# A change to a kernel

A Trainium2 kernel in raw Bass. Each change is traced through the code before it is run; then its result is given, and at the end why.

## The inputs

From the reference program:

~~~python
kernel_name = 'mk_gnn_preln_d2_gnn_r8_db41d7'
~~~

The reference program's inputs, by name, type and shape:

~~~text
x: float32 [6250, 256]
src: int32 [100000]
dst: int32 [100000]
edge_type_16: int32 [100000]
L0_gnn_Wf: float32 [16, 256, 256]
L0_gnn_Wb: float32 [16, 256, 256]
L0_gnn_loop_weight: float32 [256, 256]
L0_gnn_forward_bias: float32 [256]
L0_gnn_backward_bias: float32 [256]
L0_gnn_self_bias: float32 [256]
L1_gnn_W: float32 [256, 256]
L1_gnn_att_src: float32 [8, 32]
L1_gnn_att_dst: float32 [8, 32]
L1_gnn_bias: float32 [256]
~~~

## The kernel

This version passes the check below. Parts that the changes do not touch are left out, as marked.

~~~python
from contextlib import ExitStack
import concourse.bass as bass
from concourse import mybir
F32 = mybir.dt.float32
F16 = mybir.dt.float16
BF16 = mybir.dt.bfloat16
I16 = mybir.dt.int16
I32 = mybir.dt.int32
ALU = mybir.AluOpType
ACT = mybir.ActivationFunctionType
AX = mybir.AxisListType
P = 128
EPS = 1e-05
SLOPE = 0.2
BIG = 1e30
TINY = 1e-30
LOGN = 17
COLS = 1 << (LOGN - 7)
MINOR = 17
LOW = (1 << MINOR) - 1
INFKEY = float.fromhex("0x1.03fffep127")
NOWHERE = 1000.0
class Link:
    def __init__(self, eng, sem):
        self.eng, self.sem, self.base, self.k = eng, sem, 0, 0
    def loop(self, i, per):
        self.start, self.per = self.base + self.k, per
        self.base = self.start + i * per
        self.k = 0
    def end_loop(self, n):
        assert self.k == self.per, (self.k, self.per)
        self.base, self.k = self.start + n * self.per, 0
    def settle(self):
        self.eng.wait_ge(self.sem, self.base + self.k)
    def __call__(self, ins, wait=True):
        ins.then_inc(self.sem, 1)
        self.k += 1
        if wait:
            self.eng.wait_ge(self.sem, self.base + self.k)
class SortPlan:
    TURNS = 2 * (LOGN - 7) + 1
# ... lines 42 to 64 left out
    def turns(self, b):
        out = []
        for s in range(2):
            before = sum(self.turns_at[s][:b])
            out += [(s, before + i) for i in range(self.turns_at[s][b])]
        return out
def build(nc, x, src, dst, typ, wf, wb, wloop, bf, bb, bself, w1, att_src, att_dst, b1, out):
    N, D = x.shape
    H, F_HEAD = att_src.shape
    R = wf.shape[0]
    E = src.shape[0]
    NB = -(-N // P)
    EP = next(p for p in range(P, 0, -1) if E % p == 0)
    EW = E // EP
    assert EW + NB <= COLS and N * R <= LOW and N <= (1 << (MINOR - 4)) and R <= 16
    T = -(-(E // P + NB) // 32) * 32
    assert T <= COLS
    HALF = 8
    TQ = T // 16
    IT2 = T // 16
    HALVES = T // HALF
    DA = D + 1
    F1 = F_HEAD + 1
    DH = H * F1
    SEG = 3 * P + 2
    HT = H * 17
    NBATCH = T // 16
    CH = 7
    assert NB % CH == 0
    NCH = NB // CH
    OB = 8
    OG = (NB - 1) // OB
    GR = R // 2
    plan = SortPlan(NB)
    NSEG = -(-T // P)
    TURNS = plan.TURNS
    with ExitStack() as ctx:
        def sb(name, shape, dt):
            return ctx.enter_context(nc.sbuf_tensor(name, shape, dt))
        def sem(name):
            return ctx.enter_context(nc.semaphore(name))
# ... lines 106 to 122 left out
        bank = [ctx.enter_context(nc.psum_tensor(f"bank{i}", [P, 512], F32)) for i in range(8)]
# ... lines 124 to 126 left out
        turn_sign = sb("turn_sign", [P, 1], F32)
        ident32 = sb("ident32", [P, P], F32)
        ones32 = sb("ones32", [P, P], F32)
        thresholds = sb("thresholds", [P, NB + 1], F32)
# ... lines 131 to 133 left out
        ARENA = 4 * NB * DH
        at_rows = ARENA
        carve = carver("arena", ARENA + 4 * 16 * DH + 4 * 16 * P)
        accf, _ = carve(0, [NB * DA], F32)
        acch, _ = carve(0, [NB * DH], F32)
# ... lines 139 to 159 left out
        WSIZE = 4 * NB * DA
# ... lines 161 to 164 left out
        accb, _ = wcarve(0, [NB * DA], F32)
# ... lines 166 to 215 left out
        def scratch(name, shape):
            return nc.dram_tensor(name, shape, F32, kind="Internal").ap()
# ... lines 218 to 220 left out
        segd = nc.dram_tensor("segd", (T, SEG), BF16, kind="Internal").ap()
        locd = nc.dram_tensor("locd", (T, P), F16, kind="Internal").ap()
# ... lines 223 to 283 left out
        look_copied = sem("look_copied")
# ... lines 285 to 292 left out
        score_ready = sem("score_ready")
# ... lines 294 to 307 left out
        RING = 16
        full_rows = (NB - 1) * P
        TURN_BANK = 4
        def load_blocks(engine, s, t):
            return nc.values_load_multi_w_load_instructions(
                sblk[s][0:1, bass.ds(t, HALF)], engines=[engine], min_val=0, max_val=NB - 1,
                skip_runtime_bounds_check_because="made by a minimum with NB - 1 of a block of a node or more")[1]
# ... lines 315 to 319 left out
            def load_x(c):
                b0, b1_ = c * CH, (c + 1) * CH
                if c == NCH - 1:
                    b1_ -= 1
                sp.dma_start(x_all[:, b0:b1_, :], x[b0 * P:b1_ * P, :].rearrange("(b p) d -> p b d", p=P)).then_inc(x_in[c], 16)
# ... lines 325 to 340 left out
            def table_rows(s, it):
                rows_of = table[s].rearrange("(n r) d -> n (r d)", r=R)
                for j in range(4):
                    sp.wait_ge(rel_copied, 8 * (s * NB + it) + 2 * (j + 1))
                    sp.dma_start(rows_of[bass.ds(it * P, P), j * 4 * D:(j + 1) * 4 * D], stage[:, j % 2, :]).then_inc(stage_out[j % 2], 16)
# ... lines 346 to 367 left out
            def load_hT(it):
                sp.wait_ge(hT_again, it + 1)
                sp.dma_start(xin[:, :], hTd[bass.ds(it * P, P), :]).then_inc(hT_in, 16)
# ... lines 371 to 382 left out
            def load_batch(it, p):
                n = 2 * it + p
                sp.wait_ge(ohT_ready, n + 1)
                sp.dma_start(loc_row[:, p, :], locd.rearrange("t e -> (t e)")[bass.ds(n * 16 * P, 16 * P)].partition_broadcast(P)).then_inc(loc_in[p], 16)
                sp.wait_ge(old_ready, n + 1)
                sp.dma_start(seg[:, p, :], segd[bass.ds(n * 16, 16), :].unsqueeze(1).to_broadcast([16, H, SEG])).then_inc(seg_in[p], 16)
                sp.dma_start(chain[0:1, p, :].rearrange("p (k h j) -> p k h j", k=2, j=17),
                             chaind[bass.ds(n, 1), :, :].unsqueeze(2).to_broadcast([1, 2, H, 17])).then_inc(seg_in[p], 16)
                sp.dma_start(cont[0:1, p, :], contd[:, bass.ds(n * 16, 17)]).then_inc(seg_in[p], 16)
# ... lines 392 to 400 left out
        NCONST = 9
        @block.gpsimd
        def _(pool):
            link = Link(pool, consts)
            link(pool.memset(ident32[:, :], 0.0))
            link(pool.affine_select(out=ident32[:, :], in_=ident32[:, :], compare_op=ALU.not_equal, fill=1.0, base=0, pattern=[[-1, P]], channel_multiplier=1))
            link(pool.iota(iota_row[:, :], pattern=[[1, P]], base=0, channel_multiplier=0, allow_small_or_imprecise_dtypes=True))
            link(pool.iota(iota_p[:, :], pattern=[[0, 1]], base=0, channel_multiplier=1))
            link(pool.iota(iota_pf[:, :], pattern=[[0, 1]], base=0, channel_multiplier=1, allow_small_or_imprecise_dtypes=True))
            link(pool.iota(thresholds[:, :], pattern=[[-1, NB + 1]], base=0, channel_multiplier=0, allow_small_or_imprecise_dtypes=True))
            link(pool.iota(pad_key[:, :], pattern=[[1, NB]], base=1, channel_multiplier=0))
            link(pool.memset(ones32[:, :], 1.0))
# ... lines 413 to 454 left out
                    for q in range(4):
                        pool.wait_ge(summed, 16 * n + 4 * q + 4)
                        pool.sem_inc(pace, 1)
                        for u in range(4 * q, 4 * q + 4):
                            pool.indirect_dma_start(ring[j % 2][:, u, :], None, gtab,
                                                    bass.IndirectOffsetOnAxis(idxst[:, j, u:u + 1], 0)).then_inc(fetched[j % 2][q], 16)
        @block.scalar
        def _(act):
            def deviations(c):
                act.wait_ge(var_ready, c + 1)
                nc.scalar.activation(rstd[:, c * CH:(c + 1) * CH], mv[:, c * CH:(c + 1) * CH, 1], ACT.Sqrt, bias=eps[:, 0:1]).then_inc(std_ready, 1)
            def features(b):
                act.wait_ge(xT_psum, b + 1)
                if b >= 2:
                    act.wait_ge(hT_out, 16 * (b - 1))
                nc.scalar.activation(hT[:, b % 2, :, :], bank[0][:, 0:2 * P].rearrange("p (c n) -> p c n", n=P), ACT.Relu).then_inc(hT_ready, 1)
            def take_relation(b, g):
                if g % 2 == 0 and 4 * b + g // 2 >= 2:
                    act.wait_ge(stage_out[g // 2 % 2], 16 * (2 * b + g // 4))
                act.wait_ge(rel_psum, 8 * b + g + 1)
                nc.scalar.copy(stage[:, g // 2 % 2, (g % 2) * 2 * D:(g % 2 + 1) * 2 * D], bank[6 + g % 2][:, :]).then_inc(rel_copied, 1)
            def take_turn(s, i):
                n = s * TURNS + i
                for h in range(2):
                    act.wait_ge(turned, 2 * n + h + 1)
                    nc.scalar.copy(keys[plan.taken[i]][:, h * 512:(h + 1) * 512], bank[TURN_BANK + h][:, :]).then_inc(turn_back, 1)
            def signs_of_blocks(k):
                if k:
                    act.wait_ge(hist_signs, k)
                else:
                    act.wait_ge(blk_ready, 2)
                nc.scalar.activation(junk_act[0:EP, 0:EW], blk16[1][0:EP, :], ACT.Sign, bias=thresholds[0:EP, k:k + 1],
                                     accum_out=count[1][0:EP, k:k + 1]).then_inc(hist_signs, 1)
            def take_segments(c):
                act.wait_ge(gid_T, c + 1)
                if c >= 2:
                    act.wait_ge(seg_ready, c - 1)
                    act.wait_ge(loc_out_done, 16 * (c - 1))
                n = min(P, T - c * P)
                nc.scalar.copy(xin[0:n, (c % 2) * P:(c % 2 + 1) * P], bank[2][0:n, 0:P]).then_inc(gid_copied, 1)
                nc.scalar.copy(loc_out[0:n, c % 2, :], bank[2][0:n, P:2 * P]).then_inc(loc_copied, 1)
            act.wait_ge(consts, NCONST)
            deviations(0)
            features(0)
            h0, h1 = plan.hist[1]
            per = -(-NB // (h1 - h0))
            for b in range(NB):
                turns = plan.turns(b)
                for g in range(GR):
                    take_relation(b, g)
                    if g == 1 and b + 1 < NB:
                        features(b + 1)
                    if g == 2 and len(turns) == 2:
                        take_turn(*turns[0])
                    if g == 3 and len(turns) == 1:
                        take_turn(*turns[0])
                    if g == 7 and len(turns) == 2:
                        take_turn(*turns[1])
                    if h0 <= b < h1 and g < per and (b - h0) * per + g < NB:
                        signs_of_blocks((b - h0) * per + g)
                    if g == 5 and 0 < b - plan.segments <= NSEG:
                        take_segments(b - plan.segments - 1)
                    if g == 4 and b % CH == 3 and b // CH + 1 < NCH:
                        deviations(b // CH + 1)
            act.sem_inc(hT_again, 1)
            with act.Fori(0, NB) as it:
                act.wait_ge(hT_in, 16 * (it + 1))
                act.wait_ge(rel_psum, 8 * (NB + it))
                nc.scalar.copy(hT[:, 0, :, :].rearrange("p c n -> p (c n)"), xin[:, :]).then_inc(hT_again, 1)
                for g in range(GR):
                    if g % 2 == 0:
                        act.wait_ge(stage_out[g // 2 % 2], 16 * (2 * (NB + it) + g // 4))
                        act.sem_inc(pace, 1)
                    act.wait_ge(rel_psum, 8 * (NB + it) + g + 1)
                    nc.scalar.copy(stage[:, g // 2 % 2, (g % 2) * 2 * D:(g % 2 + 1) * 2 * D], bank[g % 2][:, :]).then_inc(rel_copied, 1)
            for j in range(2):
                act.wait_ge(stage_out[j], 16 * 4 * NB)
            act.wait_ge(rel_psum, 16 * NB)
            nc.scalar.memzero(accb).then_inc(accb_zero, 1)
            act.wait_ge(accf_folded, 1)
            nc.scalar.memzero(acch).then_inc(acch_zero, 1)
            def relu_features(b):
                act.wait_ge(n_T, b + 1)
                if b >= 2:
                    act.wait_ge(n_psum, b - 1)
                nc.scalar.activation(hT[:, b % 2, :, :], bank[b % 2][:, 0:2 * P].rearrange("p (c n) -> p c n", n=P), ACT.Relu).then_inc(n_hT, 1)
            def take_node_rows(b):
                act.wait_ge(n_psum, b + 1)
                if b >= 2:
                    act.wait_ge(n_out[b % 2], 16 * (b // 2))
                nc.scalar.copy(adst[:, b * H:(b + 1) * H], bank[2 + b % 2][:, DH:DH + H]).then_inc(n_grow, 1)
                nc.scalar.copy(grow[b % 2], bank[2 + b % 2][:, 0:DH]).then_inc(n_grow, 1)
            for c in range(NCH):
                act.wait_ge(var_ready, NCH + c + 1)
                nc.scalar.activation(rstd[:, c * CH:(c + 1) * CH], mv[:, c * CH:(c + 1) * CH, 1], ACT.Sqrt, bias=eps[:, 0:1]).then_inc(std_ready, 1)
                for b in range(c * CH, (c + 1) * CH):
                    relu_features(b)
                    if b:
                        take_node_rows(b - 1)
            take_node_rows(NB - 1)
            def take_look_up(n):
                act.wait_ge(look_psum, n + 1)
                act.wait_ge(score_ready, n + 2)
                nc.scalar.copy(look, bank[3][:, 0:P]).then_inc(look_copied, 1)
            def take_ends(n):
                act.wait_ge(ends_T, n + 1)
                for j, to in enumerate((ends_f[0:1].rearrange("p (h j) -> p j h", j=17)[:, 1:17, :],
                                        ends_b[0:1].rearrange("p (h j) -> p j h", j=17)[:, 0:16, :])):
                    nc.scalar.copy(to, bank[1][0:1, j * P:(j + 1) * P].rearrange("p (t h) -> p t h", h=H)).then_inc(ends_copied, 1)
            def weights(n, p):
                act.wait_ge(score_ready, n + 3)
                nc.scalar.activation(ring[p].rearrange("p t (h f) -> p t h f", f=F1)[:, :, :, F_HEAD],
                                     sc.rearrange("p (t h) -> p t h", h=H), ACT.Exp).then_inc(weight_ready, 1)
                act.wait_ge(old_ready, n + 3)
                nc.scalar.activation(fac[0:1], old[0:1], ACT.Exp).then_inc(weight_ready, 1)
            def batch(n, p):
                take_look_up(n)
                take_ends(n)
                weights(n, p)
            batch(0, 0)
            with act.Fori(0, (NBATCH - 2) // 2) as it:
                batch(2 * it + 1, 1)
                batch(2 * it + 2, 0)
            batch(NBATCH - 1, 1)
        @block.tensor
        def _(pe):
            pe.wait_ge(consts, NCONST)
            pe.sem_inc(agg_done, RING)
            def turn_features(b):
                pe.wait_ge(xh_ready, b + 1)
                if b:
                    pe.wait_ge(hT_ready, b)
                for c in range(2):
                    mm = nc.tensor.transpose(bank[0][:, c * P:(c + 1) * P], xh[:, b % 2, c * P:(c + 1) * P], ident32[:, :])
                mm.then_inc(xT_psum, 1)
            def own_rows(b):
                if b:
                    pe.wait_ge(self_taken, b)
                else:
                    pe.wait_ge(w_all, 16 * 9)
                for c in range(2):
                    mm = nc.tensor.matmul(bank[1][:, 0:D], hT[:, b % 2, c, :], wl[:, c, :], start=(c == 0), stop=(c == 1))
                mm.then_inc(loop_psum, 1)
            def relation(b, g):
                n = 8 * b + g
                if b == 0:
                    pe.wait_ge(w_in[g], 16)
                if n >= 2:
                    pe.wait_ge(rel_copied, n - 1)
                for c in range(2):
                    mm = nc.tensor.matmul(bank[6 + g % 2][:, :], hT[:, b % 2, c, :], wrel[:, 2 * g:2 * g + 2, c, :], start=(c == 0), stop=(c == 1))
                mm.then_inc(rel_psum, 1)
            def turn(s, i):
                n = s * TURNS + i
                pe.wait_ge(piece_done, n + 1)
                for h in range(2):
                    for q in range(4):
                        f = (4 * h + q) * P
                        mm = nc.tensor.transpose(bank[TURN_BANK + h][:, q * P:(q + 1) * P], keys[plan.given[i]][:, f:f + P], ident32[:, :])
                    mm.then_inc(turned, 1)
            def sum_counts(s):
                pe.wait_ge(hist_ready, s + 1)
                nc.tensor.matmul(bank[2][:, 0:NB], ones32[0:EP, :], count[s][0:EP, 0:NB], start=True, stop=True).then_inc(hist_psum, 1)
            def turn_segments(c):
                if c:
                    pe.wait_ge(gid_copied, c)
                    pe.wait_ge(loc_copied, c)
                else:
                    pe.wait_ge(gid_ready, 1)
                t0, t1 = c * P, min(T, (c + 1) * P)
                for j, v in enumerate((gidn, locn)):
                    mm = nc.tensor.transpose(bank[2][0:t1 - t0, j * P:(j + 1) * P], v[:, t0:t1], ident32[:, :])
                mm.then_inc(gid_T, 1)
            turn_features(0)
            for b in range(NB):
                turns = plan.turns(b)
                pe.wait_ge(hT_ready, b + 1)
                for g in range(GR):
                    relation(b, g)
                    if g == 1:
                        if b + 1 < NB:
                            turn_features(b + 1)
                        own_rows(b)
                    if g == 2 and len(turns) == 2:
                        turn(*turns[0])
                    if g == 3 and len(turns) == 1:
                        turn(*turns[0])
                    if g == 7 and len(turns) == 2:
                        turn(*turns[1])
                    if g == 5 and 0 < b - plan.segments <= NSEG:
                        turn_segments(b - plan.segments - 1)
                for s in range(2):
                    if b == plan.hist[s][1] - 1 + s:
                        sum_counts(s)
            def relations(it, g):
                n = 8 * (NB + it) + g
                pe.wait_ge(rel_copied, n - 1)
                for c in range(2):
                    mm = nc.tensor.matmul(bank[g % 2][:, :], hT[:, 0, c, :], wrel[:, 2 * g:2 * g + 2, c, :], start=(c == 0), stop=(c == 1))
                mm.then_inc(rel_psum, 1)
            def sum_tiles(k, it, nodes):
                for u in range(16):
                    if u % HALF == 0:
                        pe.wait_ge(oh_ready, 2 * (k * IT2 + it) + u // HALF + 1)
                    pe.wait_ge(gathered[u], 16 * (k * IT2 + it + 1))
                    pe.wait_ge(acc_free, 16 * (k * IT2 + it) + u + 1)
                    nc.tensor.matmul(bank[4 + u % 4][:, 0:DA], oh[:, u, :], rows[:, u, 0:DA], start=True, stop=True).then_inc(agg_done, 1)
                    if nodes and u == 1:
                        pe.wait_ge(hT_again, it + 2)
                    if nodes and u % 2:
                        relations(it, u // 2)
            for g in range(GR):
                pe.wait_ge(w_in[g], 32)
            pe.wait_ge(rel_copied, 8 * NB)
            pe.wait_ge(self_taken, NB)
            with pe.Fori(0, NB) as it:
                sum_tiles(0, it, True)
            with pe.Fori(NB, IT2) as it:
                sum_tiles(0, it, False)
            with pe.Fori(0, IT2) as it:
                sum_tiles(1, it, False)
            def turn_node(b):
                pe.wait_ge(n_xh, b + 1)
                if b >= 2:
                    pe.wait_ge(n_hT, b - 1)
                for c in range(2):
                    mm = nc.tensor.transpose(bank[b % 2][:, c * P:(c + 1) * P], xh[:, b % 2, c * P:(c + 1) * P], ident32[:, :])
                mm.then_inc(n_T, 1)
            def node_row(b):
                pe.wait_ge(n_hT, b + 1)
                if b >= 2:
                    pe.wait_ge(n_grow, 2 * (b - 1))
                for c in range(2):
                    mm = nc.tensor.matmul(bank[2 + b % 2][:, 0:DH + H], hT[:, b % 2, c, :], w1x[:, c, :], start=(c == 0), stop=(c == 1))
                mm.then_inc(n_psum, 1)
            for b in range(NB):
                turn_node(b)
                if b:
                    node_row(b - 1)
            node_row(NB - 1)
            def look_up(n, q, blks):
                if q == 0:
                    pe.wait_ge(ohT_ready, n + 3)
                    pe.wait_ge(look_copied, n)
                for u in range(8 * q, 8 * q + 8):
                    mm = nc.tensor.matmul(bank[3][:, u * H:(u + 1) * H], ohT[:, u * P:(u + 1) * P],
                                          adst[:, bass.ds(blks[u % 8] * H, H)], start=True, stop=True)
                if q == 1:
                    mm.then_inc(look_psum, 1)
            def turn_sources(p, half):
                for q in range(4):
                    pe.wait_ge(fetched[p][q], 64 * (half + 1))
                nc.tensor.transpose(bank[0][:, 0:P], ring[p].rearrange("p t (h f) -> p t h f", f=F1)[:, :, :, F_HEAD], ident32[:, :]).then_inc(src_T, 1)
            def turn_ends(n):
                pe.wait_ge(tile_max_ready, n + 1)
                nc.tensor.transpose(bank[1][0:1, 0:P], tile_max[:, P - 1:P], ident32[:, :])
                nc.tensor.transpose(bank[1][0:1, P:2 * P], tile_max[:, 0:1], ident32[:, :]).then_inc(ends_T, 1)
            def turn_carried(n):
                pe.wait_ge(carried, n + 1)
                pe.sem_inc(pace, 1)
                nc.tensor.transpose(bank[1][:, 2 * P:2 * P + 1], in_f[0:1, :], ident32[0:1, 0:1])
                nc.tensor.transpose(bank[1][:, 2 * P + 1:2 * P + 2], in_b[0:1, :], ident32[0:1, 0:1]).then_inc(carried_T, 1)
            def turn_max(n):
                pe.wait_ge(seg_max_ready, n + 1)
                nc.tensor.transpose(bank[2][:, 0:P], seg_max, ident32[:, :]).then_inc(max_T, 1)
            def factor_of_first(n):
                pe.wait_ge(oh1_ready, 2 * n + 1)
                pe.wait_ge(fac_ready, n + 1)
                pe.sem_inc(pace, 1)
                nc.tensor.matmul(bank[2][:, P:P + H], oh[0:1, 0, :], fac[0:1, :], start=True, stop=True).then_inc(fac_psum, 1)
            def aggregate(n, p, u):
                if u % HALF == 0:
                    pe.wait_ge(oh1_ready, 2 * n + u // HALF + 1)
                if u % 4 == 0:
                    pe.wait_ge(message_ready, 4 * n + u // 4 + 1)
                pe.wait_ge(added, 16 * n + u + 1)
                nc.tensor.matmul(bank[4 + u % 4][:, 0:DH], oh[:, u, :], ring[p][:, u, :], start=True, stop=True).then_inc(summed, 1)
            def batch(n, p, half, last):
                factor_of_first(n)
                for u in range(HALF):
                    aggregate(n, p, u)
                    if not last and u in (2, 5):
                        q = (u - 2) // 3
                        look_up(n + 1, q, load_blocks(mybir.EngineType.PE, 0, (n + 1) * 16 + q * HALF))
                if not last:
                    turn_sources(1 - p, half + p)
                aggregate(n, p, 8)
                if not last:
                    turn_ends(n + 1)
                aggregate(n, p, 9)
                aggregate(n, p, 10)
                if not last:
                    turn_carried(n + 1)
                aggregate(n, p, 11)
                aggregate(n, p, 12)
                if not last:
                    turn_max(n + 1)
                for u in range(13, 16):
                    aggregate(n, p, u)
            pe.sem_inc(summed, 32)
            for q in range(2):
                look_up(0, q, load_blocks(mybir.EngineType.PE, 0, q * HALF))
            turn_sources(0, 0)
            turn_ends(0)
            turn_carried(0)
            turn_max(0)
            with pe.Fori(0, (NBATCH - 2) // 2) as it:
                for p in range(2):
                    batch(2 * it + p, p, it, False)
            batch(NBATCH - 2, 0, (NBATCH - 2) // 2, False)
            batch(NBATCH - 1, 1, (NBATCH - 2) // 2, True)
        @block.vector
        def _(dve):
            V = nc.vector
            link = Link(dve, dv)
            link(V.memset(eps[:, :], EPS), wait=False)
            link(V.memset(keys[0], INFKEY))
            for s in range(2):
                link(V.memset(sidx[s][:, T:T + 16], 0), wait=False)
            dve.wait_ge(loaded, 48)
            def compose(s):
                own, other, ty = raw[0:EP, s, :], raw[0:EP, 1 - s, :], raw[0:EP, 2, :]
                lead, key = keys_i[1][0:EP, 0:EW], keys_i[0][0:EP, 0:EW]
                link(V.tensor_scalar(lead, own, float(P), None, ALU.add), wait=False)
                link(V.scalar_tensor_tensor(key, other, 4, ty, ALU.logical_shift_left, ALU.bitwise_or))
                link(V.scalar_tensor_tensor(key, lead, MINOR, key, ALU.logical_shift_left, ALU.bitwise_or))
            def blocks(s):
                tmp = keys_i[1][0:EP, 0:EW]
                link(V.tensor_scalar(tmp, raw[0:EP, s, :], 7, None, ALU.arith_shift_right))
                V.tensor_copy(blk16[s][0:EP, :], tmp).then_inc(blk_ready, 1)
                dve.wait_ge(blk_ready, s + 1)
            for s in range(2):
                blocks(s)
            compose(0)
            dve.wait_ge(consts, NCONST)
            link(V.tensor_scalar(thresholds[:, :], thresholds[:, :], 0.5, None, ALU.add), wait=False)
            link(V.tensor_scalar(pad_key[:, :], pad_key[:, :], 24, (1 << 24) - 1, ALU.logical_shift_left, ALU.bitwise_or), wait=False)
            link(V.tensor_scalar(iota_p[:, :], iota_p[:, :], 1, None, ALU.bitwise_and))
            link(V.tensor_scalar(turn_sign[:, :], iota_p[:, :], -2.0, 1.0, ALU.mult, ALU.add))
            def statistics(c):
                dve.wait_ge(x_in[c], 32 if c == NCH - 1 else 16)
                for u in range(CH):
                    link(V.bn_stats(stats[:, u, :], x_all[:, c * CH + u, :]), wait=u == CH - 1)
                for u in range(CH):
                    link(V.bn_aggr(mvs[:, u, :], stats[:, u, :]), wait=u == CH - 1)
                V.tensor_copy(mv[:, c * CH:(c + 1) * CH, :], mvs[:, :, :]).then_inc(var_ready, 1)
                dve.wait_ge(var_ready, c + 1)
            def inverse_deviation(c):
                dve.wait_ge(std_ready, c + 1)
                link(V.reciprocal(rstd[:, c * CH:(c + 1) * CH], rstd[:, c * CH:(c + 1) * CH]))
            def normalised_x(b):
                if b >= 2:
                    dve.wait_ge(xT_psum, b - 1)
                V.tensor_scalar(xh[:, b % 2, :], x_all[:, b, :], mv[:, b, 0:1], rstd[:, b:b + 1], ALU.subtract, ALU.mult).then_inc(xh_ready, 1)
            def own_rows(b):
                dve.wait_ge(loop_psum, b + 1)
                if b == 0:
                    dve.wait_ge(w_all, 16 * 9)
                dve.wait_ge(xh_ready, b + 1)
                a = x_all[:, b, :]
                V.scalar_tensor_tensor(a, bank[1][:, 0:D], 2.0, a, ALU.mult, ALU.add).then_inc(self_taken, 1)
                dve.wait_ge(self_taken, b + 1)
                link(V.tensor_tensor(a, a, bias_rows[:, 0, :], ALU.add), wait=False)
            def count_blocks(k):
                link(V.tensor_scalar(junk_dve[0:EP, 0:EW], blk16[0][0:EP, :], float(k), None, ALU.is_equal, ALU.add,
                                     accum_out=count[0][0:EP, k:k + 1]))
            def paddings(s):
                dve.wait_ge(hist_psum, s + 1)
                link(V.tensor_scalar(npad[:, :], bank[2][:, 0:NB], -0.5 if s else -1.0, None, ALU.mult))
                link(V.tensor_scalar(npad[:, :], npad[:, :], P - 1, None, ALU.bitwise_and))
                fill = keys[0][:, EW:EW + NB]
                link(V.tensor_scalar(fill, npad[:, :], iota_pf[:, 0:1], INFKEY, ALU.is_le, ALU.mult))
                link(V.tensor_tensor(fill, fill, pad_key[:, :].bitcast(F32), ALU.max))
                odd = keys[0].rearrange("p (h t l) -> p h t l", t=2, l=2)[:, :, 1, :]
                link(V.tensor_scalar(odd, odd, -1.0, None, ALU.mult))
            home = [0]
            def step(bit):
                v, w = (keys[i].rearrange("p (h t l) -> p h t l", t=2, l=1 << bit) for i in (home[0], 1 - home[0]))
                link(V.tensor_tensor(w[:, :, 0, :], v[:, :, 0, :], v[:, :, 1, :], ALU.min), wait=False)
                link(V.tensor_tensor(w[:, :, 1, :], v[:, :, 0, :], v[:, :, 1, :], ALU.max))
                home[0] = 1 - home[0]
            def opening(bit):
                v, w = (keys[i].rearrange("p (h t l) -> p h t l", t=2, l=1 << bit) for i in (home[0], 1 - home[0]))
                link(V.scalar_tensor_tensor(w[:, :, 0, :], v[:, :, 1, :], -1.0, v[:, :, 0, :], ALU.mult, ALU.min), wait=False)
                link(V.scalar_tensor_tensor(w[:, :, 1, :], v[:, :, 1, :], -1.0, v[:, :, 0, :], ALU.mult, ALU.max))
                home[0] = 1 - home[0]
            def opening_by_turns(bit):
                v, w = (keys[i].rearrange("p (h s t l) -> p h s t l", s=2, t=2, l=1 << bit) for i in (home[0], 1 - home[0]))
                for s in range(2):
                    for t, op in ((0, ALU.min), (1, ALU.max)):
                        link(V.scalar_tensor_tensor(w[:, :, s, t, :], v[:, :, s, 1 - s, :], -1.0, v[:, :, s, s, :], ALU.mult, op),
                             wait=s == 1 and t == 1)
                home[0] = 1 - home[0]
            def low_levels(first, end):
                for k in range(first, end):
                    if k == 7:
                        v = keys[home[0]]
                        link(V.tensor_scalar(v, v, turn_sign[:, 0:1], None, ALU.mult))
                        opening(6)
                    elif k > 1:
                        opening_by_turns(k - 1)
                    else:
                        step(0)
                    for j in range(k - 2, -1, -1):
                        step(j)
            def piece(s, i):
                if i:
                    dve.wait_ge(turn_back, 2 * (s * TURNS + i))
                    home[0] = plan.taken[i - 1]
                if i and i % 2 == 0:
                    for j in range(6, -1, -1):
                        step(j)
                elif i:
                    k = 8 + i // 2
                    if k < LOGN:
                        opening_by_turns(k - 8)
                    else:
                        opening(k - 8)
                    for j in range(k - 9, -1, -1):
                        step(j)
                assert home[0] == plan.given[i], (s, i)
                dve.sem_inc(piece_done, 1)
            def unpack(s):
                dve.wait_ge(turn_back, 2 * (s + 1) * TURNS)
                key = keys_i[plan.taken[-1]][:, 0:T]
                tmp = keys_i[plan.given[-1]][:, 0:T]
                link(V.tensor_scalar(tmp, key, LOW, None, ALU.bitwise_and))
                link(V.tensor_scalar(sidx[s][:, 0:T], tmp, float(N * R - 1), None, ALU.min), wait=False)
                link(V.tensor_scalar(junk_dve, tmp, float(N * R - 1), NOWHERE, ALU.is_gt, ALU.mult))
                link(V.tensor_scalar(tmp, key, 24, None, ALU.arith_shift_right))
                link(V.tensor_scalar(sblk[s][:, :], tmp, -1.0, float(NB - 1), ALU.add, ALU.min))
                link(V.tensor_scalar(tmp, key, MINOR, P - 1, ALU.arith_shift_right, ALU.bitwise_and))
                link(V.tensor_tensor(sloc[s][:, :], tmp, junk_dve, ALU.add))
                dve.sem_inc(sorted_out, 1)
                if s == 0:
                    link(V.tensor_scalar(tmp, key, MINOR, None, ALU.arith_shift_right), wait=False)
                    link(V.tensor_copy(locn, sloc[0][:, :]))
                    link(V.scalar_tensor_tensor(gidn, junk_dve, 0.5 / NOWHERE, tmp, ALU.mult, ALU.add))
                    dve.sem_inc(gid_ready, 1)
            def segments(c):
                dve.wait_ge(gid_copied, c + 1)
                n = min(P, T - c * P)
                g = xin[0:n, (c % 2) * P:(c % 2 + 1) * P]
                q = seg_out[0:n, c % 2, :]
                if c >= 2:
                    dve.wait_ge(seg_out_done, 16 * (c - 1))
                link(V.memset(q[:, 0:1], -BIG), wait=False)
                link(V.memset(q[:, P:P + 1], -BIG), wait=False)
                link(V.memset(q[:, 3 * P + 1:SEG], 0.0), wait=False)
                link(V.tensor_tensor(q[:, 1:P], g[:, 1:P], g[:, 0:P - 1], ALU.not_equal), wait=False)
                link(V.tensor_scalar(q[:, P + 1:2 * P + 1], g, g[:, 0:1], -BIG, ALU.not_equal, ALU.mult), wait=False)
                link(V.tensor_scalar(q[:, 2 * P + 1:3 * P + 1], g, g[:, P - 1:P], -BIG, ALU.not_equal, ALU.mult))
                link(V.tensor_scalar(q[:, 1:P], q[:, 1:P], -BIG, None, ALU.mult))
                dve.sem_inc(seg_ready, 1)
            def chains():
                dve.wait_ge(last_in, 16)
                first, last = gidn[0:1], lrow[0:1]
                link(V.memset(crow[0:1, 0:1], -BIG), wait=False)
                link(V.memset(crow[0:1, T:T + 1], -BIG), wait=False)
                link(V.memset(chain_row[0:1], -BIG), wait=False)
                link(V.tensor_tensor(crow[0:1, 1:T], first[:, 1:T], last[:, 0:T - 1], ALU.not_equal))
                link(V.tensor_scalar(crow[0:1, 1:T], crow[0:1, 1:T], -BIG, None, ALU.mult), wait=False)
                link(V.tensor_tensor(last, first, last, ALU.not_equal))
                link(V.tensor_scalar(last, last, -BIG, None, ALU.mult))
                of_tile = last.rearrange("p (n j) -> p n j", j=16)
                link(V.tensor_tensor(chain_row[0:1, :, 0, 1:17], of_tile, crow[0:1, 0:T].rearrange("p (n j) -> p n j", j=16), ALU.add), wait=False)
                link(V.tensor_tensor(chain_row[0:1, :, 1, 0:16], of_tile, crow[0:1, 1:T + 1].rearrange("p (n j) -> p n j", j=16), ALU.add))
                dve.sem_inc(chain_made, 1)
            def attention_columns():
                dve.wait_ge(w_all, 16 * 9)
                for c in range(2):
                    w = w1x[:, c, 0:DH].rearrange("p (h f) -> p h f", f=F1)
                    prod = xin[:, :].rearrange("p (h f) -> p h f", h=H)
                    for j, to in enumerate((w[:, :, F_HEAD:F1], w1x[:, c, DH:DH + H].unsqueeze(2))):
                        link(V.tensor_tensor(prod, w[:, :, 0:F_HEAD], att_rows[:, j, :].rearrange("p (h f) -> p h f", h=H), ALU.mult))
                        link(V.tensor_reduce(to, prod, AX.X, ALU.add))
            statistics(0)
            inverse_deviation(0)
# ... lines 933 to 981 left out
            def one_hots(s, n, slot):
                at = sloc[s][:, bass.ds(n * HALF, HALF)].unsqueeze(2).to_broadcast([P, HALF, P])
                V.tensor_tensor(slot, iota_row[:, :].unsqueeze(1).to_broadcast([P, HALF, P]), at, ALU.is_equal).then_inc(oh_ready, 1)
            def blocks_of(s, t):
                return load_blocks(mybir.EngineType.DVE, s, t)
            def degrees(s, total):
                d = total.rearrange("p (b d) -> p b d", d=DA)[:, :, D]
                link(V.tensor_scalar(has[s][:, :], d, 0.0, None, ALU.is_gt), wait=False)
                link(V.tensor_scalar(inv[s][:, :], d, 1.0, None, ALU.max))
                link(V.reciprocal(inv[s][:, :], inv[s][:, :]))
                link(V.tensor_tensor(inv[s][:, :], inv[s][:, :], has[s][:, :], ALU.mult))
            def mean_of(s, total, b):
                a = xr[:, bass.ds(b * D, D)]
                link(V.scalar_tensor_tensor(a, total[:, bass.ds(b * DA, D)], inv[s][:, bass.ds(b, 1)], a, ALU.mult, ALU.add))
                link(V.scalar_tensor_tensor(a, bias_rows[:, 1 + s, :], has[s][:, bass.ds(b, 1)], a, ALU.mult, ALU.add))
            def sum_tiles(s, total, it, last):
                for h in range(2):
                    n = 2 * it + h
                    blks = blocks_of(s, n * HALF)
                    if not (last and h):
                        one_hots(s, n + 1, oh[:, (1 - h) * HALF:(2 - h) * HALF, :])
                    for u in range(HALF):
                        tg = s * T + n * HALF + u
                        a = total[:, bass.ds(blks[u] * DA, DA)]
                        dve.wait_ge(agg_done, RING + tg + 1)
                        dve.wait_ge(acc_free, 4 + tg)
                        V.tensor_tensor(a, a, bank[4 + u % 4][:, 0:DA], ALU.add).then_inc(acc_free, 1)
            link.settle()
            one_hots(0, 0, oh[:, 0:HALF, :])
            with dve.Fori(0, IT2 - 1) as it:
                sum_tiles(0, accf, it, False)
            sum_tiles(0, accf, IT2 - 1, True)
            dve.wait_ge(acc_free, 4 + T)
            degrees(0, accf)
# ... lines 1016 to 1023 left out
            with dve.Fori(NB, IT2 - 1) as it:
                sum_tiles(1, accb, it, False)
            sum_tiles(1, accb, IT2 - 1, True)
            dve.wait_ge(acc_free, 4 + 2 * T)
            degrees(1, accb)
            link(V.tensor_scalar(sidx[0][:, 0:T], sidx[0][:, 0:T], 4, None, ALU.arith_shift_right))
            dve.sem_inc(idx_ready, 1)
            def normalised(b):
                if b >= 2:
                    dve.wait_ge(n_T, b - 1)
                V.tensor_scalar(xh[:, b % 2, :], x_all[:, b, :], mv[:, b, 0:1], rstd[:, b:b + 1], ALU.subtract, ALU.mult).then_inc(n_xh, 1)
            def finished(b):
                a = x_all[:, b, :]
                link(V.scalar_tensor_tensor(a, accb[:, b * DA:b * DA + D], inv[1][:, b:b + 1], a, ALU.mult, ALU.add))
                link(V.scalar_tensor_tensor(a, bias_rows[:, 2, :], has[1][:, b:b + 1], a, ALU.mult, ALU.add))
                link(V.bn_stats(stats[:, b % CH, :], a))
# ... lines 1040 to 1058 left out
            def by_head(v):
                return v.rearrange("p (t h) -> p t h", h=H)
            def one_hots_T(n, p, half):
                dve.wait_ge(loc_in[p], 16 * (half + 1))
                dve.wait_ge(look_psum, n)
                V.tensor_scalar(ohT, loc_row[:, p, :], iota_pf[:, 0:1], None, ALU.is_equal).then_inc(ohT_ready, 1)
            def one_hots_1(n, h):
                at = sloc[0][:, bass.ds(n * 16 + h * HALF, HALF)].unsqueeze(2).to_broadcast([P, HALF, P])
                V.tensor_tensor(oh[:, h * HALF:(h + 1) * HALF, :], iota_row[:, :].unsqueeze(1).to_broadcast([P, HALF, P]), at, ALU.is_equal).then_inc(oh1_ready, 1)
            def maxima_of_tiles(n, p, half):
                dve.wait_ge(seg_in[p], 48 * (half + 1))
                dve.wait_ge(src_T, n + 1)
                dve.sem_inc(pace, 1)
                link(V.tensor_tensor_scan(first_max, seg[:, p, 0:P], bank[0][:, 0:P], 0.0, ALU.add, ALU.max))
                link(V.tensor_tensor_scan(tile_max[:, ::-1], seg[:, p, 1:P + 1][:, ::-1], first_max[:, ::-1], 0.0, ALU.add, ALU.max))
                dve.sem_inc(tile_max_ready, 1)
            def carry(n, p):
                dve.wait_ge(ends_copied, 2 * n + 2)
                dve.sem_inc(pace, 1)
                link(V.tensor_tensor_scan(run_f[0:1], chain[0:1, p, 0:HT], ends_f[0:1], 0.0, ALU.add, ALU.max), wait=False)
                link(V.tensor_tensor_scan(run_b[0:1, ::-1], chain[0:1, p, HT:2 * HT][:, ::-1], ends_b[0:1, ::-1], 0.0, ALU.add, ALU.max))
                rf, rb, ef = (v[0:1].rearrange("p (h j) -> p h j", j=17) for v in (run_f, run_b, ends_f))
                pen = cont[0:1, p, :].unsqueeze(1).to_broadcast([1, H, 17])
                for to, run, j in ((in_f, rf, 0), (in_b, rb, 1)):
                    link(V.tensor_tensor(to[0:1].rearrange("p (t h) -> p h t", h=H), run[:, :, j:j + 16], pen[:, :, j:j + 16], ALU.add), wait=False)
                link(V.tensor_copy(ef[:, :, 0:1], rf[:, :, 16:17]))
                dve.sem_inc(carried, 1)
            def maxima_of_segments(n, p):
                dve.wait_ge(carried_T, n + 1)
                dve.sem_inc(pace, 1)
                link(V.scalar_tensor_tensor(seg_max, seg[:, p, P + 1:2 * P + 1], bank[1][:, 2 * P:2 * P + 1], tile_max, ALU.add, ALU.max))
                link(V.scalar_tensor_tensor(seg_max, seg[:, p, 2 * P + 1:3 * P + 1], bank[1][:, 2 * P + 1:2 * P + 2], seg_max, ALU.add, ALU.max))
                dve.sem_inc(seg_max_ready, 1)
            def heads_of(p):
                return ring[p].rearrange("p t (h f) -> p t h f", f=F1)
            def source_terms(n, p):
                dve.wait_ge(look_copied, n + 1)
                dve.sem_inc(pace, 1)
                link(V.tensor_tensor(by_head(zsrc), heads_of(p)[:, :, :, F_HEAD], by_head(look), ALU.add))
                link(V.scalar_tensor_tensor(zsrc, zsrc, SLOPE, zsrc, ALU.mult, ALU.max))
# ... lines 1099 to 1114 left out
            def rescale_first(n, blk):
                dve.wait_ge(weight_ready, 2 * n + 2)
                dve.sem_inc(pace, 1)
                link(V.tensor_scalar(fac[0:1], fac[0:1], -1.0, None, ALU.add))
                dve.sem_inc(fac_ready, 1)
            def apply_factor(n, blk):
                a = acch[:, bass.ds(blk * DH, DH)].rearrange("p (h f) -> p h f", f=F1)
                dve.wait_ge(fac_psum, n + 1)
                dve.wait_ge(added, 4 + 16 * n)
                dve.sem_inc(pace, 1)
                link(V.scalar_tensor_tensor(a, bank[2][:, P:P + H].unsqueeze(2).to_broadcast([P, H, F1]), 1.0, a, ALU.add, ALU.mult))
            def messages(p, q):
                v = heads_of(p)[:, 4 * q:4 * q + 4]
                f = v[:, :, :, 0:F_HEAD]
                V.tensor_tensor(f, f, v[:, :, :, F_HEAD:F1].to_broadcast([P, 4, H, F_HEAD]), ALU.mult).then_inc(message_ready, 1)
            def add(n, u, blk):
                a = acch[:, bass.ds(blk * DH, DH)]
                dve.wait_ge(summed, 32 + 16 * n + u + 1)
                dve.wait_ge(added, 4 + 16 * n + u)
                V.tensor_tensor(a, a, bank[4 + u % 4][:, 0:DH], ALU.add).then_inc(added, 1)
            def batch(n, p, half, last):
                m, r, after = n + 1, 1 - p, half + p
                blks = blocks_of(0, n * 16)
                one_hots_1(n, 1)
                if not last:
                    one_hots_T(m, r, after)
                rescale_first(n, blks[0])
                messages(p, 0)
                apply_factor(n, blks[0])
                messages(p, 1)
                add(n, 0, blks[0])
                messages(p, 2)
                add(n, 1, blks[1])
                add(n, 2, blks[2])
                messages(p, 3)
                for u in range(3, 8):
                    add(n, u, blks[u])
                blks = blocks_of(0, n * 16 + HALF)
                if not last:
                    one_hots_1(m, 0)
                    maxima_of_tiles(m, r, after)
                add(n, 8, blks[0])
                add(n, 9, blks[1])
                if not last:
                    carry(m, r)
                    source_terms(m, r)
                add(n, 10, blks[2])
                add(n, 11, blks[3])
                if not last:
                    maxima_of_segments(m, r)
                add(n, 12, blks[4])
                add(n, 13, blks[5])
                if not last:
                    scores(m, r)
                add(n, 14, blks[6])
                add(n, 15, blks[7])
# ... lines 1171 to 1189 left out
            batch(NBATCH - 2, 0, (NBATCH - 2) // 2, False)
            batch(NBATCH - 1, 1, (NBATCH - 2) // 2, True)
            dve.wait_ge(added, 4 + T)
            af = acch.rearrange("p (b h f) -> p b h f", h=H, f=F1)
# ... lines 1194 to 1205 left out
def kernel(**inputs):
# ... lines 1207 to 1211 left out
    def given(name):
        a = np.ascontiguousarray(inputs[name])
        arrays["in_" + name] = a
        return nc.dram_tensor("in_" + name, a.shape, mybir.dt.from_np(a.dtype), kind="ExternalInput").ap()
# ... lines 1216 to 1218 left out
    out = nc.dram_tensor("out", inputs["x"].shape, F32, kind="ExternalOutput").ap()
# ... lines 1220 to 1222 left out
~~~

## The check

Each version is built for the chip and then run in the instruction-level simulator with its race detector on. The run must end, and the outputs must be finite and agree with the reference within bounds. A version can fail by a data race, a semaphore race, a deadlock, NaN or inf, wrong values, a read of memory that it has not written, or a refusal by the build. The simulator fills memory that was never written with NaN and refuses most reads of bytes that still belong to an earlier tile. The race detector takes semaphore waits and drains, with what follows from them, as order. Queue order serves between TensorE's matmuls and transposes, except in the row-tile case below; on another engine it does not order a compute instruction's write after an earlier compute instruction's read, whatever the distance. It also counts as data races, when nothing orders them, two engines on one PSUM bank and 32-partition quadrant, reads included; two matmuls from different row tiles of one tiling mode into one bank and quadrant; and two Pool instructions in which different Q7 cores both read or both write the same 16 partitions, the cores being counted from each operand's start partition. A wait on an engine's compute instruction covers its earlier compute instructions. Most reads of SBUF or PSUM bytes last written under another tensor's name are refused, padding included.

## Change 1, to the kernel above

~~~diff
--- before.py
+++ after.py
@@ -652,12 +652,18 @@
                 for c in range(2):
                     mm = nc.tensor.matmul(bank[g % 2][:, :], hT[:, 0, c, :], wrel[:, 2 * g:2 * g + 2, c, :], start=(c == 0), stop=(c == 1))
                 mm.then_inc(rel_psum, 1)
+            filler = ident32[:, :].bitcast(BF16)
+            def keep_busy(u):
+                for _ in range(2):
+                    nc.tensor.matmul(bank[4 + u % 4][:, 2 * P + H:4 * P], filler[:, 0:P], filler[:, 0:2 * P - H], start=True, stop=True)
             def sum_tiles(k, it, nodes):
                 for u in range(16):
                     if u % HALF == 0:
                         pe.wait_ge(oh_ready, 2 * (k * IT2 + it) + u // HALF + 1)
                     pe.wait_ge(gathered[u], 16 * (k * IT2 + it + 1))
                     pe.wait_ge(acc_free, 16 * (k * IT2 + it) + u + 1)
+                    if not nodes:
+                        keep_busy(u)
                     nc.tensor.matmul(bank[4 + u % 4][:, 0:DA], oh[:, u, :], rows[:, u, 0:DA], start=True, stop=True).then_inc(agg_done, 1)
                     if nodes and u == 1:
                         pe.wait_ge(hT_again, it + 2)
@@ -728,6 +734,7 @@
                 if u % 4 == 0:
                     pe.wait_ge(message_ready, 4 * n + u // 4 + 1)
                 pe.wait_ge(added, 16 * n + u + 1)
+                keep_busy(u)
                 nc.tensor.matmul(bank[4 + u % 4][:, 0:DH], oh[:, u, :], ring[p][:, u, :], start=True, stop=True).then_inc(summed, 1)
             def batch(n, p, half, last):
                 factor_of_first(n)
~~~

### Trace

1. Hunks, in order.
 - Hunk 1a adds `filler = ident32[:, :].bitcast(BF16)`, a view of SBUF `ident32`, and `keep_busy(u)`: two matmuls into `bank[4 + u % 4]`, columns `2 * P + H` to `4 * P`. They carry no wait or increment.
 - Hunk 1b calls `keep_busy(u)` in `sum_tiles` when `nodes` is False, between the `acc_free` wait and the real matmul.
 - Hunk 2 calls it in `aggregate`, between the `added` wait and the real matmul. No semaphore, pool or allocation changes.

2. Shapes.
 - The transpose of `ring[p]...[:, :, :, F_HEAD]` flattens 16 tiles by H into `bank[0][:, 0:P]`, so H = 8.
 - `bank[0]` takes D in two blocks of P, and `bank[1][:, 0:D]` is made with K in two halves. `stage` takes 2*D columns from a full 512-column bank, so D = 256.
 - `prod = xin.rearrange("p (h f)", h=H)` is the output of the product of `w[:, :, 0:F_HEAD]` and `att_rows`. `xin` has 256 columns, as the copy of `xin` into `hT` needs, so F_HEAD = 32, F1 = 33 and DH = 264.
 - Filler output is columns 264 to 511, which is 248. The moving operand `filler[:, 0:2 * P - H]` is 248 columns. The stationary is 128 columns on 128 partitions, giving 128 output partitions.
 - The output ends at byte 2048 of the bank, so it stays in one bank.

3. Operand legality. Both operands are bf16 in SBUF and the output is F32 in PSUM, which the TensorE rules allow. 128 fp32 columns are 512 bytes, or 256 bf16 elements, so 0:248 is inside if the view widens its last dimension. The printed `bitcast` uses keep the width; the width-changing case is the builder's, and no printed line decides it. Names `BF16`, `H` and `P` are defined before use, and `keep_busy` precedes both callers in the same function. `u` is a Python integer in both.

4. Are the bytes written and finite? Pool writes `ident32` by `memset` and `affine_select` on `consts`. PE begins with `pe.wait_ge(consts, NCONST)`. 1.0 in fp32 is 0x3F800000, so its bf16 halves are 0 and 1.0. The products are finite. The tensor name is unchanged, and later transposes still rely on `ident32` being the identity, so a later overwrite would already spoil them.

5. Does a filler meet DVE in the bank during `sum_tiles`? DVE runs `dve.wait_ge(acc_free, 4 + tg)` before add tg, so `acc_free` is 4 + tg at that point and each add gives one. PE waits `acc_free` >= tg + 1.
 - The first call with `nodes` False has k=0, it=NB, u=0, tg=16*NB. The wait means adds 0 to tg-4 are complete. The bank's previous user is tile tg-4, whose add is that last one.
 - For u=5 in a middle trip, bank 5 was used at tg-4, also u=1 modulo 4. Same result.
 - For the last, k=1, u=15, tg=2T-1, add 2T-5 is complete.
 The fillers come after this wait, so the previous reader is finished.

6. Can DVE start on the bank while fillers run? Add tg waits `agg_done` >= RING + tg + 1, raised by the real matmul issued after the fillers. The Trainium skill's TensorE page says matmuls start and complete in program order, so both fillers are finished. The next filler in that bank is at tg+4, behind `acc_free` >= tg+5, which includes add tg.

7. `aggregate`, same test. PE waits `added` >= 16n+u+1; DVE adds after `added` >= 4+16n+u and `summed` >= 32+16n+u+1. At n=0, u=0..3 the wait needs the starting count of 4, whose increments are left out. Bank 4's earlier user is then add 2T-4 of phase one. DVE has waited `acc_free` >= 4+2T before `degrees(1, accb)`, and sends `var_ready` and `n_xh` work later; PE's `turn_node` waits `n_xh`, so PE is past those adds anyway. At n=5, u=6, `added` >= 87 covers adds through 82, i.e. u=2 of the same bank. At u=15 of the last batch it covers u=11. These close.

8. Do the fillers' `start=True` flags destroy anything? The Trainium skill's PSUM page says such a matmul clears bits, not data, over the whole bank in its quadrants. The real matmul that follows is itself `start=True, stop=True`, so it overwrites columns 0:257 or 0:264 and never accumulates. Open two-step groups (`relations`, `node_row`) sit in banks 0 to 3 in these phases. Relations in banks 6 and 7 are in the first phase, closed by `pe.wait_ge(rel_copied, 8 * NB)`.

9. PE neighbours. `factor_of_first` and `turn_carried` have K=1 but target banks 2 and 1. Fillers and real matmuls in banks 4 to 7 use all 128 rows, so no different row tiles share a bank. The two fillers overwriting each other are in queue order. ScalarE touches banks 0 to 3 in these phases.

10. Liveness. Fillers wait for nothing and increment nothing, so `agg_done`, `summed` and every Pool or DVE count keep their values. Only PE time grows.

11. Weighing. The riskiest access is the filler write into a bank that DVE was reading; `pe.wait_ge(acc_free, ...)` and `pe.wait_ge(added, 16 * n + u + 1)` stand before it. What remains is the widening bitcast, a small build risk. The forecast is that the version passes.

Verdict before the run: it passes the check (chance of passing: 91 in 100).

### Result

The version passed the check.

## Why change 1 passed

A near version failed with a data race:

~~~text
PsumBankConflict: PSUM bank conflict (core 0): Activation READ(bank3) and the earlier PE WRITE(bank3) both use PSUM bank 3, partitions 0-31, and nothing orders them: the earlier instruction is PE instruction #4914 and engine Activation is only synchronized with PE instructions through #4907.
Prior Instruction I-6691 :  PE Matmult out=[dt.float32@bank3_set+256:[[512, 128], [1, 256]]] in=[dt.bfloat16@ident32_set:[[256, 128], [1, 256]], dt.bfloat16@ident32_set:[[256, 128], [1, 128]]] start_tensor_calc=True stop_tensor_calc=True tile_size=(128, 128) tile_position=(0, 0) 
[cut]
~~~

From that version to this one:

~~~diff
--- before.py
+++ after.py
@@ -654,7 +654,7 @@
                 mm.then_inc(rel_psum, 1)
             filler = ident32[:, :].bitcast(BF16)
-            def keep_busy(times):
-                for _ in range(times):
-                    nc.tensor.matmul(bank[3][:, 2 * P:4 * P], filler[:, 0:P], filler, start=True, stop=True)
+            def keep_busy(u):
+                for _ in range(2):
+                    nc.tensor.matmul(bank[4 + u % 4][:, 2 * P + H:4 * P], filler[:, 0:P], filler[:, 0:2 * P - H], start=True, stop=True)
             def sum_tiles(k, it, nodes):
                 for u in range(16):
@@ -663,7 +663,7 @@
                     pe.wait_ge(gathered[u], 16 * (k * IT2 + it + 1))
                     pe.wait_ge(acc_free, 16 * (k * IT2 + it) + u + 1)
+                    if not nodes:
+                        keep_busy(u)
                     nc.tensor.matmul(bank[4 + u % 4][:, 0:DA], oh[:, u, :], rows[:, u, 0:DA], start=True, stop=True).then_inc(agg_done, 1)
-                    if not nodes:
-                        keep_busy(1)
                     if nodes and u == 1:
                         pe.wait_ge(hT_again, it + 2)
@@ -735,6 +735,6 @@
                     pe.wait_ge(message_ready, 4 * n + u // 4 + 1)
                 pe.wait_ge(added, 16 * n + u + 1)
+                keep_busy(u)
                 nc.tensor.matmul(bank[4 + u % 4][:, 0:DH], oh[:, u, :], ring[p][:, u, :], start=True, stop=True).then_inc(summed, 1)
-                keep_busy(1)
             def batch(n, p, half, last):
                 factor_of_first(n)
~~~

The easiest place to break is a filler write into a PSUM bank that another engine still reads. PSUM conflicts go by bank and 32-partition quadrant, as the message and the Trainium skill's PSUM page state, so the disjoint columns 264 to 511 protect nothing.

The near version wrote `bank[3][:, 2 * P:4 * P]` after the real matmul, and bank 3 is read by Activation. Its message pairs such a filler, PE #4914, with an Activation read of bank 3 ordered only through #4907. The reader is likely `nc.scalar.copy(look, bank[3][:, 0:P])`, which waits on `look_psum`; fillers of later `aggregate` calls follow that increment. The message's reader line is cut.

This version writes `bank[4 + u % 4]`, which Activation does not read in these phases. DVE does, so position matters. The fillers stand after `pe.wait_ge(acc_free, ...)` or `pe.wait_ge(added, 16 * n + u + 1)`, which cover the add four tiles earlier, given the starting counts of 4 that DVE's own waits imply. They stand before the real matmul whose `agg_done` or `summed` increment releases the next add, and a wait on it covers PE's earlier instructions. That matmul has `start=True, stop=True` and overwrites its own columns, so cleared bits cost nothing.

On a chip. No chip run of this version is shown, and a pass in the simulator leaves that open.

The trace in hindsight. The forecast was right. Steps 5, 6 and 7 decided it: the fillers lie between the wait for the old reader and the increment that frees the next one. Recounted, 16·5+6+1 = 87 less 4 gives adds 0 to 82, and 512−264 = 248 columns hold.



Step 7 names the left-out starting count of `added`; step 5 needs the same for `acc_free` without saying so. Step 3's open doubt, whether `bitcast` widens the last dimension, is settled: the near version's message prints `dt.bfloat16@ident32_set` with 256 columns, and this version built and passed. Step 9 listed ScalarE's banks 0 to 3, the very fact on which the near version failed.

To carry over. When dummy matmuls are added to keep TensorE busy, check every reader of the whole bank they write, whatever the columns, and check that they sit after the wait for its last reader and before the increment that releases the next.
